# Two-block network: RNN, expert layer, convolution, then a sigmoid column scan

A Trainium2 kernel in raw Bass, and a series of changes to it. Each change is traced through the code, then its result is given.

The kernel first normalizes 64 chunks of `x`: SP loads `XS`, PE transposes, DVE and GpSimd make the statistics, ACT writes `XT`, and PE and ACT move the result into `X`. A software pipeline of slots then runs RNN, expert, convolution and normalization stages for 256 groups, each stage delayed by its entry in `LAG`. Finished rows are spilled to `lt_rows` and reloaded into the two row slots of `XR` for a final scan. There PE adds a `VT` product of the previous column to the `FWST` product already in PSUM, ACT applies a sigmoid into `YS`, DVE adds `YS` to `X`, and SP stores it. The engines are ordered by hand-written semaphore counts such as `y2`, `pre2`, `wx2_ps`, `lr_ld` and `added`.

## The inputs

The reference program's inputs, by name, type and shape:

~~~text
x: float32 [32, 128, 32, 32]
L0_conv_gamma: float32 [128]
L0_conv_beta: float32 [128]
L0_conv_w_in: float32 [256, 128]
L0_conv_b_in: float32 [256]
L0_conv_w_ih: float32 [512, 256]
L0_conv_b_ih: float32 [512]
L0_conv_w_hh: float32 [512, 512]
L0_conv_b_hh: float32 [512]
L0_conv_w_out: float32 [128, 512]
L0_conv_b_out: float32 [128]
L0_ffn_router_w: float32 [128, 8]
L0_ffn_router_b: float32 [8]
L0_ffn_expert_w: float32 [8, 128, 128]
L0_ffn_expert_b: float32 [8, 128]
L1_conv_kernel: float32 [128, 9, 1, 128]
L1_conv_bias: float32 [128]
L1_ffn_W: float32 [128, 128]
L1_ffn_V: float32 [128, 128]
L1_ffn_gamma: float32 [128]
L1_ffn_beta: float32 [128]
~~~

## The kernel

This version passes the check below. Parts that the changes do not touch are left out, as marked.

~~~python
import concourse.bass as bass
from concourse import mybir
from contextlib import ExitStack
F32R = mybir.dt.float32r
F32 = mybir.dt.float32
BF16 = mybir.dt.bfloat16
U32 = mybir.dt.uint32
ALU = mybir.AluOpType
ACT = mybir.ActivationFunctionType
B, C, HH, WW = 32, 128, 32, 32
L = HH * WW
STEPS = 4
TOK = STEPS * B
GROUPS = L // STEPS
PER_ROW = WW // STEPS
IMGS = B // PER_ROW
RIN, RH = 256, 512
KI, KH = RIN // 128, RH // 128
NE = 8
TAPS, PAD = 9, 4
EPS_C, EPS_T, EPS_BN = 1e-6, 1e-5, 1e-5
LAG = dict(z=0, rnn=1, moe=2, put=3, conv=PER_ROW + 3, ln=PER_ROW + 4, wx=PER_ROW + 5)
def stages_in(slot):
    return frozenset(s for s, lag in LAG.items() if 0 <= slot - lag < GROUPS)
def segments():
    pairs = (GROUPS + max(LAG.values()) + 1) // 2
    kind = [(stages_in(2 * p), stages_in(2 * p + 1), stages_in(2 * p + 2)) for p in range(pairs)]
    out = []
    for p in range(pairs):
        if out and kind[p] == kind[out[-1][0]]:
            out[-1][1] += 1
        else:
            out.append([p, 1])
    return [tuple(x) for x in out]
def metaformer(nc, x, w_inT, b_in, w_ihT, b_ih, w_hhT, b_hh, w_outT, b_out, gamma0, beta0,
# ... lines 36 to 38 left out
    with ctx:
        def sb(name, shape, dt=F32):
            return ctx.enter_context(nc.sbuf_tensor(name, shape, dt))
        def sem(name):
            return ctx.enter_context(nc.semaphore(name))
        X = sb("X", [128, B, L])
        XR = sb("XR", [128, 2, L])
        LROW = sb("LROW", [128, 2, WW, B])
        CI = sb("CI", [128, 2, B, WW])
        Y = sb("Y", [128, B, WW])
        WHH = sb("WHH", [128, KH, RH])
        WIH = sb("WIH", [128, KI, RH])
        WIN = sb("WIN", [128, RIN])
        WINS = sb("WINS", [128, RIN])
        WOUT = sb("WOUT", [128, KH, C])
        EWH, EWL = (sb(n, [128, NE * C], F32R) for n in ("EWH", "EWL"))
        RW = sb("RW", [128, NE])
        CW = sb("CW", [128, TAPS * C])
        FW = sb("FW", [128, C])
        FWT = sb("FWT", [128, C])
        VT = sb("VT", [128, C])
        EB = sb("EB", [NE, C])
        RB = sb("RB", [128, NE])
        BIN = sb("BIN", [128, KI])
        ZB = sb("ZB", [128, KI])
        BOUT = sb("BOUT", [128, 1])
        CB = sb("CB", [128, 1])
        G0, B0, G1, B1 = (sb(n, [128, 1]) for n in ("G0", "B0", "G1", "B1"))
        BX = sb("BX", [3 * KH, 128], BF16)
        SEL = sb("SEL", [3 * KH, KH * B], BF16)
        IDRW = sb("IDRW", [128, 128 + NE])
        IDN, RWC = IDRW[:, 0:128], IDRW[:, 128:128 + NE]
        STX = sb("STX", [128, 2, 4, 6])
        MVX = sb("MVX", [128, 4, 4, 2])
        VX, MX0, RX, NX = (sb(n, [128, 4, 4]) for n in ("VX", "MX0", "RX", "NX"))
        IOTA = sb("IOTA", [128, NE])
        NHALF = sb("NHALF", [128, 4])
        WXS = sb("WXS", [128, GROUPS // 2, 6])
# ... lines 77 to 81 left out
        XIN = sb("XIN", [128, 2, TOK])
        TH = sb("TH", [128, KI, TOK])
        INP = sb("INP", [128, 2, KI, TOK])
        HTOK = sb("HTOK", [128, 128])
        H = sb("H", [128, 2, KH, STEPS, B])
        TC = sb("TC", [128, TOK])
        TCH, TCL = (sb(n, [128, TOK], F32R) for n in ("TCH", "TCL"))
        ACC = sb("ACC", [128, C])
        ACC2 = sb("ACC2", [128, C])
        XLT = sb("XLT", [128, C])
        LTOK = sb("LTOK", [128, C])
        T3C = sb("T3C", [128, TOK])
        LC = sb("LC", [128, TOK])
        CC = sb("CC", [128, IMGS, WW + 2 * PAD])
        GP = sb("GP", [128, 128])
        GR = sb("GR", [128, NE])
        GA = sb("GA", [128, NE])
        GB = sb("GB", [128, NE])
        GT = sb("GT", [NE, TOK])
        LG = sb("LG", [128, NE])
        MX = sb("MX", [128, 8])
        IX = sb("IX", [128, 8], U32)
        IXF = sb("IXF", [128, 8])
# ... lines 105 to 109 left out
        bank = [ctx.enter_context(nc.psum_tensor(f"bank{i}", [128, 512], F32)) for i in range(8)]
        bPRE = bank[0:2]
        EPS_BANKS = [bank[2], bank[3]]
        bZ, bC, bT, bM = bank[4], bank[5], bank[6], bank[7]
        WXSF = WXS[:, :, :].rearrange("p t s -> p (t s)")
        BRA = WXSF[0:1, 0:RH]
        BRB = INP[0:1, :, :, :].rearrange("p a k n -> p (a k n)")
        BHI = WXSF[0:1, 512:768].bitcast(BF16)
        BMID = XIN[0:1, :, :].rearrange("p a n -> p (a n)").bitcast(BF16)
        CEN = HTOK
        BLO = TH[0:1, :, :].rearrange("p k n -> p (k n)").bitcast(BF16)
        STAT0 = H[:, 0, :, :, :].rearrange("p k s b -> p (k s b)")[:, 0:64 * 6].rearrange("p (t s) -> p t s", s=6)
        FWS, FWST = T3C, LC
        XS = CI[:, :, :, :].rearrange("p a b w -> p (a b w)").rearrange("p (u n) -> p u n", u=4)
        XT = LROW[:, :, :, :].rearrange("p a w b -> p (a w b)").rearrange("p (u n) -> p u n", u=4)
        EWRAW = Y[:, :, :].rearrange("p b w -> p (b w)")
        XF = X[:, :, :].rearrange("p b l -> p (b l)")
        YS = Y[:, :, :].rearrange("p b w -> p (b w)").rearrange("p (w b) -> p w b", w=WW)
        x_ld = [sem(f"x_ld{i}") for i in range(4)]
        w_ld = sem("w_ld")
        b3_ld = sem("b3_ld")
        consts = sem("consts")
        pool_own, dve_own = sem("pool_own"), sem("dve_own")
        (tin_ps, mvx_ready, rx_ready, xt_ready, tout_ps, x_ready, norm_done, ewc_ps, ewc_sb, mv0_ready, r0_ready, zb_ps, sh0_ready,
# ... lines 134 to 137 left out
        (xin_ready, z_ps, th_ready, inp_ready, pre_ready, tanh_done, ht_ps, h_sb, o_ps, tc_ready, t1_ps, moe_ps,
         mv1_ready, r1_ready, mx_ready, e_ready, g_ready, gt_ps, gt_sb, acc_ps, acc_sb, comb_done, mv2_ready,
         r2_ready, xlt_ready, t23_ps, xl_sb, cc_ready, conv_ps, y_ready, t3c_ready, t4_ps, mv3_ready, r3_ready,
         l_tok, t5_ps, lc_sb, wx_ps, wxs, lrow, spilled, xr_ld) = (sem(n) for n in (
             "xin_ready", "z_ps", "th_ready", "inp_ready", "pre_ready", "tanh_done", "ht_ps", "h_sb", "o_ps", "tc_ready", "t1_ps",
             "moe_ps", "mv1_ready", "r1_ready", "mx_ready", "e_ready", "g_ready", "gt_ps", "gt_sb",
             "acc_ps", "acc_sb", "comb_done", "mv2_ready", "r2_ready", "xlt_ready", "t23_ps", "xl_sb", "cc_ready",
             "conv_ps", "y_ready", "t3c_ready", "t4_ps", "mv3_ready", "r3_ready", "l_tok", "t5_ps", "lc_sb",
             "wx_ps", "wxs", "lrow", "spilled", "xr_ld"))
        (mv4_ready, r4_ready, fws_ready, fwst_ps, fwst_sb, lr_ld, wx2_ps, pre2, y2, added, stored) = (
            sem(n) for n in ("mv4_ready", "r4_ready", "fws_ready", "fwst_ps", "fwst_sb", "lr_ld", "wx2_ps", "pre2",
                             "y2", "added", "stored"))
        stx, mv_own = sem("stx"), sem("mv_own")
        tch_ready, tcl_ready = sem("tch_ready"), sem("tcl_ready")
        (pv1, pv2, pv3, x3_ready, comb, st1, st2, st3, lg, gate, gr_ready, px1, px2) = (sem(n) for n in (
            "pv1", "pv2", "pv3", "x3_ready", "comb", "st1", "st2", "st3", "lg", "gate", "gr_ready", "px1", "px2"))
        SEGS = segments()
        WARM = 384
        ZERO = INP[:, 0, :, :].rearrange("p k n -> p (k n)").bitcast(BF16)
        weights = [(WHH[:, :, :], w_hhT), (WIH[:, :, :], w_ihT), (WIN[:, :], w_inT), (WOUT[:, :, :], w_outT),
                   (EWRAW, expert_w), (RW[:, :], router_w), (CW[:, :], conv_w), (FW[:, :], ffn_w), (VT[:, :], ffn_vT),
                   (EB[:, :], expert_b), (BIN[:, :], b_in), (BOUT[:, :], b_out), (CB[:, :], conv_b),
                   (G0[:, :], gamma0), (B0[:, :], beta0), (G1[:, :], gamma1), (B1[:, :], beta1),
                   (BRA, b_ih), (BRB, b_hh), (RB[:, :], router_b.partition_broadcast(128))]
        W_LD = 16 * len(weights)
        sp_waits, pool_waits, dve_waits = sem("sp_waits"), sem("pool_waits"), sem("dve_waits")
        def wait_first(eng, s, value, count):
            eng.wait_ge(s, value)
            eng.sem_inc(count, 1)
        block = ctx.enter_context(nc.Block())
        def run(body):
            def over(eng):
                for p0, n in SEGS:
                    def pair(p, base):
                        for s in (0, 1):
                            body(p * 2 + s, s, stages_in(base + s), stages_in(base + s + 1))
                    if n == 1:
                        pair(p0, 2 * p0)
                    else:
                        with eng.Fori(p0, p0 + n) as p:
                            pair(p, 2 * p0)
            return over
        CHUNKS = B * L // 512
        def skewed(eng, first, second, lag):
            for t in range(8):
                first(t, t % 4)
                if t >= lag:
                    second(t - lag, (t - lag) % 4)
            with eng.Fori(2, CHUNKS // 4) as k:
                for u in range(4):
                    first(k * 4 + u, u)
                    second(k * 4 + (u - lag), (u - lag) % 4)
            for t in range(CHUNKS - lag, CHUNKS):
                second(t, t % 4)
        @block.sync
        def _(sp):
            def x_chunk(k, u, first=False):
                if not first:
                    wait_first(sp, tin_ps, (k - 1) * 4 + u + 1, sp_waits)
                sp.dma_start(XS[:, u, :], x[bass.ds((k & 15) * 2 + u // 2, 1), :, 512 * (u % 2):512 * (u % 2) + 512
                                            ].rearrange("b c l -> (b c) l")).then_inc(x_ld[u], 16)
# ... lines 199 to 203 left out
            def some_row(r):
                return r & (HH - 1)
            def xr_load(r):
                wait_first(sp, xr_ld, 16 * r, sp_waits)
                sp.dma_start(xr_row(r), x_row(r)).then_inc(xr_ld, 16)
            def xr_row(r):
                return XR[:, bass.ds(r & 1, 1), :].rearrange("p a (b w) -> p (a b) w", b=B)
            def x_row(r):
                return x[:, :, bass.ds(some_row(r) * WW, WW)].rearrange("b c w -> c b w")
            def spill(r):
                wait_first(sp, lrow, PER_ROW * (r + 1), sp_waits)
                wait_first(sp, spilled, 16 * (r + 2), sp_waits)
                sp.dma_start(lt_rows[bass.ds(some_row(r), 1), :, :].rearrange("r c n -> (r c) n"),
                             LROW[:, bass.ds(r & 1, 1), :, :].rearrange("p a w b -> p (a w b)")).then_inc(spilled, 16)
            for r in range(4):
                if r >= 2:
                    wait_first(sp, tc_ready, PER_ROW * (r - 1), sp_waits)
                xr_load(r)
            with sp.Fori(0, HH - 4) as r:
                spill(r)
                wait_first(sp, tc_ready, PER_ROW * (r + 3), sp_waits)
                xr_load(r + 4)
            def lr_load(r):
                wait_first(sp, lr_ld, 16 * r, sp_waits)
                sp.dma_start(XR[:, bass.ds(r & 1, 1), :].rearrange("p a n -> p (a n)"),
                             lt_rows[bass.ds(some_row(r), 1), :, :].rearrange("r c n -> (r c) n")).then_inc(lr_ld, 16)
            for r in range(HH - 4, HH):
                spill(r)
                if r == HH - 4:
                    wait_first(sp, tc_ready, GROUPS, sp_waits)
                    lr_load(0)
                    lr_load(1)
            wait_first(sp, spilled, 16 * (HH + 2), sp_waits)
            def four_rows(q, loads):
                for u in range(loads):
                    wait_first(sp, wx2_ps, 16 * q + 4 * u + 4, sp_waits)
                    lr_load(q * 4 + u + 2)
                wait_first(sp, added, 8 * q + 8, sp_waits)
                sp.dma_start(out[:, :, bass.ds((q & 7) * 4 * WW, 4 * WW)].rearrange("b c l -> c b l"),
                             X[:, :, bass.ds((q & 7) * 4 * WW, 4 * WW)]).then_inc(stored, 16)
            with sp.Fori(0, HH // 4 - 1) as q:
                four_rows(q, 4)
            four_rows(HH // 4 - 1, 2)
            wait_first(sp, stored, 16 * (HH // 4), sp_waits)
        @block.gpsimd
        def _(pool):
            own = [0]
            def link(ins):
                own[0] += 1
                ins.then_inc(pool_own, 1)
                pool.wait_ge(pool_own, own[0])
# ... lines 255 to 270 left out
            def rstd(r, v, mv, eps, ready):
                link(nc.gpsimd.tensor_scalar(v[:, :], mv[:, 1:2], eps, None, ALU.add))
                nc.gpsimd.tensor_tensor(r[:, :], v[:, :], NHALF[:, 0:1], ALU.pow).then_inc(ready, 1)
# ... lines 274 to 286 left out
            def gather(i, s):
                nc.gpsimd.tensor_copy(XIN[:, s, :].rearrange("p (s b) -> p s b", s=STEPS),
                                      X[:, :, bass.ds((i & (GROUPS - 1)) * STEPS, STEPS)].rearrange("p b s -> p s b")
                                      ).then_inc(xin_ready, 1)
# ... lines 291 to 294 left out
            def slot(i, s, on, nxt):
                q, l, n, o = i - LAG["conv"], i - LAG["ln"], i - LAG["put"], i - LAG["moe"]
                if "conv" in on:
                    if "put" in on:
                        pool.wait_ge(xl_sb, n)
                    else:
                        pool.wait_ge(xl_sb, GROUPS)
                    pool.wait_ge(conv_ps, q)
                    pool.wait_ge(y_ready, q)
                    b0 = (q & (PER_ROW - 1)) * IMGS
                    row = (q >> 3) & (HH - 1)
                    nc.gpsimd.tensor_tensor(
                        CC[:, :, PAD:PAD + WW],
                        CI[:, :, :, :].rearrange("p a b w -> p (a b) w")[:, bass.ds((row & 1) * B + b0, IMGS), :],
                        Y[:, bass.ds(b0, IMGS), :], ALU.add).then_inc(cc_ready, 1)
                if "z" in nxt:
                    wait_first(pool, z_ps, i, pool_waits)
# ... lines 312 to 332 left out
                if "conv" in on:
# ... lines 334 to 338 left out
                    t3 = T3C[:, :].rearrange("p (b w) -> p b w", b=IMGS)
                    nc.gpsimd.tensor_tensor(t3, here, Y[:, bass.ds(b0, IMGS), :], ALU.add).then_inc(t3c_ready, 1)
                    wait_first(pool, t3c_ready, q + 1, pool_waits)
                    nc.gpsimd.tensor_copy(here, t3).then_inc(x3_ready, 1)
                if "ln" in on:
                    pool.wait_ge(lc_sb, l + 1)
                    row = (l >> 3) & (HH - 1)
                    wait_first(pool, spilled, 16 * row + 16, pool_waits)
                    nc.gpsimd.tensor_copy(
                        LROW[:, :, :, :].rearrange("p a w b -> p (a w) b")[
                            :, bass.ds((row & 1) * WW, WW), bass.ds((l & (PER_ROW - 1)) * IMGS, IMGS)],
                        LC[:, :].rearrange("p (b w) -> p w b", b=IMGS)).then_inc(lrow, 1)
            run(slot)(pool)
            pool.wait_ge(x3_ready, GROUPS)
            nc.gpsimd.memset(INP[:, 0, :, :], 0.0)
            nc.gpsimd.memset(YS[:, WW - 1, :], 0.0).then_inc(y2, 1)
            pool.wait_ge(mv4_ready, 1)
            rstd(R4, V4, MV4, EPS_BN, r4_ready)
        @block.scalar
        def _(act):
            for dst, src in weights:
                act.dma_start(dst, src).then_inc(w_ld, 16)
            def normed(t, u):
                act.wait_ge(rx_ready, t + 1)
                for j in range(4):
                    last = nc.scalar.activation(XT[:, u, j * 128:(j + 1) * 128], bank[u][:, j * 128:(j + 1) * 128],
                                                ACT.Identity, scale=RX[:, u, j:j + 1], bias=NX[:, u, j:j + 1])
                last.then_inc(xt_ready, 1)
            def evict(t, u):
                act.wait_ge(tout_ps, t + 1)
                nc.scalar.copy(XF[:, bass.ds((t & (CHUNKS - 1)) * 512, 512)], bank[4 + u][:, :]).then_inc(x_ready, 1)
            skewed(act, normed, evict, 2)
            act.wait_ge(b_split, 1)
            for j in range(KH):
                for part, src in enumerate((BHI, BMID, BLO)):
                    act.dma_start(BX[3 * j + part:3 * j + part + 1, :], src[:, j * 128:(j + 1) * 128]).then_inc(b_rows, 16)
            def slot(i, s, on, nxt):
                g, o, n, q, l = i - 1, i - LAG["moe"], i - LAG["put"], i - LAG["conv"], i - LAG["ln"]
                def step(t):
                    if "rnn" in on:
                        act.wait_ge(pre_ready, STEPS * g + t + 1)
                        nc.scalar.activation(HTOK[:, :], bPRE[t % 2][:, 0:128], ACT.Tanh).then_inc(tanh_done, 1)
                    if t == 0 and "put" in on:
                        act.wait_ge(gt_ps, n + 1)
                        nc.scalar.copy(GT[:, :], bM[0:NE, 256:256 + TOK]).then_inc(gt_sb, 1)
                    if "rnn" in on:
                        act.wait_ge(ht_ps, STEPS * g + t + 1)
                        nc.scalar.copy(H[:, 1 - s, :, t, :], bPRE[t % 2][:, 128:256].rearrange("p (k b) -> p k b", k=KH)
                                       ).then_inc(h_sb, 1)
                step(0)
                if "put" in on:
                    act.wait_ge(acc_ps, n + 1)
                    act.wait_ge(t23_ps, n)
                    nc.scalar.copy(ACC[:, :], bT[:, 0:C]).then_inc(acc_sb, 1)
                if "z" in on:
                    act.wait_ge(z_ps, i + 1)
                    act.wait_ge(inp_ready, i)
                    for k in range(KI):
                        last = nc.scalar.activation(TH[:, k, :], bZ[:, k * TOK:(k + 1) * TOK], ACT.Tanh,
# ... lines 398 to 401 left out
                if "conv" in on:
                    act.wait_ge(conv_ps, q + 1)
                    nc.scalar.activation(Y[:, bass.ds((q & (PER_ROW - 1)) * IMGS, IMGS), :],
                                         bC[:, 0:TOK].rearrange("p (b w) -> p b w", b=IMGS), ACT.Relu,
                                         bias=CB[:, 0:1]).then_inc(y_ready, 1)
                if "moe" in on:
                    act.wait_ge(mx_ready, o + 1)
                    nc.scalar.activation(EX[:, :], MX[:, 0:1], ACT.Exp, scale=-1.0, bias=MX[:, 1:2]).then_inc(e_ready, 1)
                step(3)
                if "put" in on:
                    act.wait_ge(t23_ps, n + 1)
                    nc.scalar.copy(X[:, :, bass.ds((n & (GROUPS - 1)) * STEPS, STEPS)].rearrange("p b s -> p s b"),
                                   bC[:, 0:TOK].rearrange("p (s b) -> p s b", s=STEPS))
                    nc.scalar.copy(
                        CI[:, :, :, :].rearrange("p a b w -> p (a b) w")[
                            :, bass.ds(((n >> 3) & 1) * B, B), bass.ds((n & (PER_ROW - 1)) * STEPS, STEPS)
                        ].rearrange("p b s -> p s b"),
                        bC[:, TOK:2 * TOK].rearrange("p (s b) -> p s b", s=STEPS)).then_inc(xl_sb, 1)
                if "ln" in on:
                    act.wait_ge(t5_ps, l + 1)
                    if "wx" in on:
                        act.wait_ge(wx_ps, l)
                        act.wait_ge(lrow, l)
                    nc.scalar.copy(LC[:, :], bC[:, 2 * C:3 * C]).then_inc(lc_sb, 1)
            run(slot)(act)
            act.wait_ge(fwst_sb, 1)
            def row(r, first=False):
                for w in range(WW):
                    if w % 16 == 15 and not (first and w == 15):
                        act.wait_ge(added, 2 * r + w // 16)
                    act.wait_ge(pre2, WW * r + w + 1)
                    nc.scalar.activation(YS[:, w, :], bank[w // 16][:, (w % 16) * B:(w % 16 + 1) * B], ACT.Sigmoid,
                                         bias=SH1[:, 0:1]).then_inc(y2, 1)
            row(0, first=True)
            with act.Fori(1, HH) as r:
                row(r)
        @block.vector
        def _(dve):
            own = [0]
            def link(ins):
                own[0] += 1
                ins.then_inc(dve_own, 1)
                dve.wait_ge(dve_own, own[0])
# ... lines 445 to 447 left out
            link(nc.vector.tensor_tensor(BRB, BRA, BHI[:, :], ALU.subtract))
            link(nc.vector.tensor_copy(BMID[:, :], BRB))
            link(nc.vector.tensor_tensor(BRA, BRB, BMID[:, :], ALU.subtract))
            nc.vector.tensor_copy(BLO[:, :], BRA).then_inc(b_split, 1)
            def over_channels(t, u):
                dve.wait_ge(tin_ps, t + 1)
                for j in range(4):
                    last = nc.vector.bn_stats(STX[:, u % 2, j, :], bank[u][:, j * 128:(j + 1) * 128])
                last.then_inc(stx, 1)
                if not isinstance(t, int) or t >= 4:
                    over_tokens(t - 4, u)
                wait_first(dve, stx, t + 1, dve_waits)
                for j in range(4):
                    last = nc.vector.bn_aggr(MVX[:, u, j, :], STX[:, u % 2, j, :])
                last.then_inc(mv_own, 1)
                dve.wait_ge(mv_own, t + 1)
                nc.vector.tensor_scalar(MX0[:, u, :], MVX[:, u, :, 0], -1.0, None, ALU.mult)
                nc.vector.tensor_scalar(VX[:, u, :], MVX[:, u, :, 1], EPS_C, None, ALU.add).then_inc(mvx_ready, 1)
            def over_tokens(t, u):
                at = t & (CHUNKS - 1)
                dve.wait_ge(x_ready, t + 1)
                nc.vector.bn_stats(STAT0[:, bass.ds(at, 1), :].rearrange("p t s -> p (t s)"),
                                   XF[:, bass.ds(at * 512, 512)]).then_inc(norm_done, 1)
            for t in range(4):
                over_channels(t, t)
            with dve.Fori(1, CHUNKS // 4) as k:
                for u in range(4):
                    over_channels(k * 4 + u, u)
            for t in range(CHUNKS - 4, CHUNKS):
                over_tokens(t, t % 4)
            dve.wait_ge(ewc_ps, 1)
            link(nc.vector.tensor_copy(EWH[:, 0:512], bank[0][:, :]))
            nc.vector.tensor_tensor(EWL[:, 0:512], bank[0][:, :], EWH[:, 0:512], ALU.subtract).then_inc(ewc_sb, 1)
            dve.wait_ge(ewc_ps, 2)
            link(nc.vector.tensor_copy(EWH[:, 512:1024], bank[1][:, :]))
            nc.vector.tensor_tensor(EWL[:, 512:1024], bank[1][:, :], EWH[:, 512:1024], ALU.subtract).then_inc(ewc_sb, 1)
            dve.wait_ge(ewc_ps, 3)
            nc.vector.tensor_copy(RWC, bank[2][:, 0:NE]).then_inc(ewc_sb, 1)
            dve.wait_ge(ewc_ps, 4)
            nc.vector.tensor_copy(FWT[:, :], bank[3][:, 0:C]).then_inc(ewc_sb, 1)
            dve.wait_ge(norm_done, 64)
            nc.vector.bn_aggr(MV0[:, :], STAT0[:, :, :].rearrange("p t s -> p (t s)")).then_inc(mv0_ready, 1)
# ... lines 490 to 494 left out
            dve.wait_ge(zb_ps, 1)
            nc.vector.tensor_tensor(ZB[:, :], bank[7][:, 0:KI], BIN[:, :], ALU.add).then_inc(zb_ready, 1)
            dve.wait_ge(consts, 14)
            def slot(i, s, on, nxt):
                o, n, l, w = i - LAG["moe"], i - LAG["put"], i - LAG["ln"], i - LAG["wx"]
                if "moe" in on:
# ... lines 501 to 505 left out
                    nc.vector.scalar_tensor_tensor(
                        TC[:, :].rearrange("p (s b) -> p s b", s=STEPS), bM[:, 0:TOK].rearrange("p (s b) -> p s b", s=STEPS),
                        BOUT[:, 0:1], src.rearrange("p b s -> p s b"), ALU.add, ALU.add).then_inc(tc_ready, 1)
                if "z" in on:
                    dve.wait_ge(th_ready, i + 1)
# ... lines 511 to 515 left out
                def experts(es):
                    for e in es:
                        src = EPS_BANKS[e // 4][:, (e % 4) * C:(e % 4 + 1) * C]
                        acc = (ACC, ACC2)[e % 2]
                        if e >= 2:
                            dve.wait_ge(comb, NE * n + e - 1)
                        if e == 1:
                            ins = nc.vector.tensor_scalar(ACC2[:, :], src, GR[:, 1:2], None, ALU.mult)
                        else:
                            ins = nc.vector.scalar_tensor_tensor(acc[:, :], src, GR[:, e:e + 1], acc[:, :], ALU.mult, ALU.add)
                        ins.then_inc(comb, 1)
# ... lines 527 to 538 left out
                if "put" in on:
                    experts(range(4, NE))
                    dve.wait_ge(comb, NE * n + NE)
                    nc.vector.tensor_tensor(ACC[:, :], ACC[:, :], ACC2[:, :], ALU.add).then_inc(comb_done, 1)
                if "ln" in on:
                    dve.wait_ge(r3_ready, l + 1)
                    nc.vector.tensor_scalar(LTOK[:, :], bT[:, 256:256 + C], MV3[:, 0:1], R3[:, 0:1],
                                            ALU.subtract, ALU.mult).then_inc(l_tok, 1)
                if "put" in on:
                    dve.wait_ge(comb_done, n + 1)
                    nc.vector.bn_stats(ST2[:, :], ACC[:, :]).then_inc(st2, 1)
                    wait_first(dve, st2, n + 1, dve_waits)
                    nc.vector.bn_aggr(MV2[:, :], ST2[:, :]).then_inc(mv2_ready, 1)
# ... lines 552 to 586 left out
                if "wx" in on and s != LAG["wx"] % 2:
                    dve.wait_ge(wx_ps, w + 1)
                    nc.vector.bn_stats(WXS[:, bass.ds((w >> 1) & (GROUPS // 2 - 1), 1), :].rearrange("p t s -> p (t s)"),
                                       bZ[:, 256:256 + 2 * TOK]).then_inc(wxs, 1)
            run(slot)(dve)
            dve.wait_ge(wxs, GROUPS // 2)
            nc.vector.bn_aggr(MV4[:, :], WXS[:, :, :].rearrange("p t s -> p (t s)")).then_inc(mv4_ready, 1)
            dve.wait_ge(r4_ready, 1)
            link(nc.vector.tensor_tensor(SC1[:, :], G1[:, :], R4[:, :], ALU.mult))
            nc.vector.tensor_scalar(FWS[:, :], FW[:, :], SC1[:, 0:1], None, ALU.mult).then_inc(fws_ready, 1)
            link(nc.vector.tensor_tensor(TMP1[:, :], MV4[:, 0:1], SC1[:, :], ALU.mult))
            link(nc.vector.tensor_tensor(SH1[:, :], B1[:, :], TMP1[:, :], ALU.subtract))
            dve.wait_ge(fwst_ps, 1)
            nc.vector.tensor_copy(FWST[:, :], bank[7][:, 0:C]).then_inc(fwst_sb, 1)
            with dve.Fori(0, HH) as r:
                for h in range(2):
                    dve.wait_ge(y2, WW * r + 16 * (h + 1) + 1)
                    here = X[:, :, bass.ds((r & (HH - 1)) * WW + 16 * h, 16)]
                    nc.vector.tensor_tensor(here, here, YS[:, 16 * h:16 * h + 16, :].rearrange("p w b -> p b w"),
                                            ALU.add).then_inc(added, 1)
        @block.tensor
        def _(pe):
            mm = nc.tensor.matmul
            pe.wait_ge(consts, 1)
            def tokens(t, u):
                pe.wait_ge(x_ld[u], 16 * (t // 4 + 1) if isinstance(t, int) else 4 * (t - u) + 16)
                if not isinstance(t, int) or t >= 4:
                    pe.wait_ge(xt_ready, t - 3)
                for j in range(4):
                    last = nc.tensor.transpose(bank[u][:, j * 128:(j + 1) * 128], XS[:, u, j * 128:(j + 1) * 128],
                                               IDN)
                last.then_inc(tin_ps, 1)
            def channels(t, u):
                pe.wait_ge(xt_ready, t + 1)
                if not isinstance(t, int) or t >= 4:
                    pe.wait_ge(x_ready, t - 3)
                for j in range(4):
                    last = nc.tensor.transpose(bank[4 + u][:, j * 128:(j + 1) * 128], XT[:, u, j * 128:(j + 1) * 128],
                                               IDN)
                last.then_inc(tout_ps, 1)
# ... lines 627 to 630 left out
            for h in range(2):
                mm(bank[h][:, :], CEN[:, :], EWRAW[:, 512 * h:512 * h + 512], start=True, stop=True).then_inc(ewc_ps, 1)
            mm(bank[2][:, 0:NE], CEN[:, :], RW[:, :], start=True, stop=True).then_inc(ewc_ps, 1)
            nc.tensor.transpose(bank[3][:, 0:C], FW[:, :], IDN).then_inc(ewc_ps, 1)
            pe.wait_ge(ewc_sb, 4)
            pe.wait_ge(sh0_ready, 1)
# ... lines 637 to 642 left out
            def slot(i, s, on, nxt):
                g, o, n = i - 1, i - LAG["moe"], i - LAG["put"]
                q, l, w = i - LAG["conv"], i - LAG["ln"], i - LAG["wx"]
                def inputs(t, par):
                    pre = bPRE[t % 2]
                    mm(pre[:, 0:128], SEL[:, :], BX[:, :], start=True, stop=False, skip_group_check=True)
                    for k in range(KI):
                        for j in range(KH):
                            mm(pre[B * j:B * j + B, 0:128], INP[:, par, k, t * B:(t + 1) * B],
                               WIH[:, k, j * 128:(j + 1) * 128], start=False, stop=False, skip_group_check=True)
# ... lines 653 to 683 left out
                if "put" in on:
                    pe.wait_ge(gt_sb, n + 1)
                    mm(bT[:, 0:C], GT[:, :], EB[:, :], start=False, stop=True, skip_group_check=True).then_inc(acc_ps, 1)
                if "moe" in on:
                    pe.wait_ge(h_sb, STEPS * (o + 1))
                    for k in range(KH):
                        last = mm(bM[:, 0:TOK], WOUT[:, k, :], H[:, s, k, :, :].rearrange("p s b -> p (s b)"),
                                  start=(k == 0), stop=(k == KH - 1))
                    last.then_inc(o_ps, 1)
                step(1)
                if "ln" in on:
                    if "put" in on:
                        pe.wait_ge(acc_sb, n + 1)
                    pe.wait_ge(t3c_ready, l + 1)
                    nc.tensor.transpose(bT[:, 256:256 + C], T3C[:, :], IDN).then_inc(t4_ps, 1)
                if "conv" in on:
                    pe.wait_ge(cc_ready, q + 1)
                    if "ln" in on:
                        pe.wait_ge(lc_sb, l)
                def expert_part(p):
                    h, k = p // 3, p % 3
                    tok, w4 = ((TCH, EWH), (TCH, EWL), (TCL, EWH))[k]
                    return mm(EPS_BANKS[h][:, :], tok[:, :], w4[:, 512 * h:512 * h + 512], start=(k == 0), stop=(k == 2))
                def taps(a, b):
                    for k in range(a, b):
                        last = mm(bC[:, 0:TOK].rearrange("p (b w) -> p b w", b=IMGS), CW[:, k * C:(k + 1) * C],
                                  CC[:, :, k:k + WW], start=(k == 0), stop=(k == TAPS - 1))
                    return last
                if "conv" in on:
# ... lines 713 to 730 left out
                if "wx" in on:
# ... lines 732 to 736 left out
                    half = TOK * ((s + LAG["wx"]) % 2)
                    mm(bZ[:, 256 + half:256 + half + TOK], FWT[:, :], LC[:, :], start=True, stop=True).then_inc(wx_ps, 1)
                if "ln" in on:
                    if "conv" in on:
                        pe.wait_ge(y_ready, q + 1)
                    pe.wait_ge(l_tok, l + 1)
                    nc.tensor.transpose(bC[:, 2 * C:3 * C], LTOK[:, :], IDN).then_inc(t5_ps, 1)
                if "put" in on:
                    pe.wait_ge(xlt_ready, n + 1)
                    if "conv" in on:
                        pe.wait_ge(y_ready, q + 1)
                    nc.tensor.transpose(bC[:, 0:C], ACC[:, :], IDN)
                    nc.tensor.transpose(bC[:, C:2 * C], XLT[:, :], IDN).then_inc(t23_ps, 1)
            run(slot)(pe)
            pe.wait_ge(fws_ready, 1)
            nc.tensor.transpose(bank[7][:, 0:C], FWS[:, :], IDN).then_inc(fwst_ps, 1)
            pe.wait_ge(fwst_sb, 1)
            def inputs(r, quarter):
                pe.wait_ge(lr_ld, 16 * (r + 1))
                at = 8 * B * (quarter % 2)
                src = XR[:, :, :].rearrange("p a (w b) -> p (a w) b", b=B)
                mm(bank[quarter // 2][:, at:at + 8 * B].rearrange("p (w b) -> p w b", b=B), FWST[:, :],
                   src[:, bass.ds((r & 1) * WW + 8 * quarter, 8), :],
                   start=(quarter % 2 == 0), stop=True, skip_group_check=True).then_inc(wx2_ps, 1)
            inputs(0, 0)
            inputs(0, 1)
            def zeros(cols):
                mm(bank[6][:, 0:cols], ZERO[:, 0:128], ZERO[:, 0:cols], start=True, stop=True)
            def row(r, last_row):
                for w in range(WW):
                    pe.wait_ge(y2, WW * r + w + 1)
                    mm(bank[w // 16][:, (w % 16) * B:(w % 16 + 1) * B], VT[:, :], YS[:, (w - 1) % WW, :],
                       start=False, stop=True, skip_group_check=True).then_inc(pre2, 1)
                    if w in (4, 8):
                        inputs(r, 2 + w // 8)
                    elif w in (20, 24) and not last_row:
                        inputs(r + 1, w // 8 - 2)
                    else:
                        zeros(512)
                        zeros(512)
                    zeros(WARM)
            with pe.Fori(0, HH - 1) as r:
                row(r, False)
            row(HH - 1, True)
def kernel(x, L0_conv_gamma, L0_conv_beta, L0_conv_w_in, L0_conv_b_in, L0_conv_w_ih, L0_conv_b_ih, L0_conv_w_hh,
           L0_conv_b_hh, L0_conv_w_out, L0_conv_b_out, L0_ffn_router_w, L0_ffn_router_b, L0_ffn_expert_w,
           L0_ffn_expert_b, L1_conv_kernel, L1_conv_bias, L1_ffn_W, L1_ffn_V, L1_ffn_gamma, L1_ffn_beta):
    import numpy as np
    import concourse.bacc as bacc
    from concourse.bass_utils import run_bass_kernel_spmd
    def parts(w):
        w = np.asarray(w)
        return w.reshape(-1, 128, w.shape[-1]).transpose(1, 0, 2)
    def col(v):
        return np.asarray(v).reshape(-1, 128).T
    def row(v):
        return np.asarray(v).reshape(1, -1)
# ... lines 794 to 807 left out
    for name, a in ins.items():
        a = np.ascontiguousarray(a)
        arrays[f"in_{name}"] = a
        args[name] = nc.dram_tensor(f"in_{name}", a.shape, mybir.dt.from_np(a.dtype), kind="ExternalInput").ap()
    lt_rows = nc.dram_tensor("lt_rows", (HH, C, L), F32).ap()
    out = nc.dram_tensor("out", (B, C, L), F32, kind="ExternalOutput").ap()
# ... lines 814 to 817 left out
~~~

## The check

Each version is built for the chip and then run in the instruction-level simulator with its race detector on. The run must end, and the outputs must be finite and agree with the reference within bounds. A version can fail by a data race (a PSUM bank conflict among them), a semaphore race, a deadlock, NaN or inf, wrong values, a read of memory that it has not written, or a refusal by the build. The simulator fills memory that was never written with NaN and refuses most reads of bytes that still belong to an earlier tile.

## Change 1, to the kernel above

~~~diff
--- before.py
+++ after.py
@@ -152,7 +152,8 @@
         (pv1, pv2, pv3, x3_ready, comb, st1, st2, st3, lg, gate, gr_ready, px1, px2) = (sem(n) for n in (
             "pv1", "pv2", "pv3", "x3_ready", "comb", "st1", "st2", "st3", "lg", "gate", "gr_ready", "px1", "px2"))
         SEGS = segments()
-        WARM = 384
+        HB = B // 2
+        WARM = 512
         ZERO = INP[:, 0, :, :].rearrange("p k n -> p (k n)").bitcast(BF16)
         weights = [(WHH[:, :, :], w_hhT), (WIH[:, :, :], w_ihT), (WIN[:, :], w_inT), (WOUT[:, :, :], w_outT),
                    (EWRAW, expert_w), (RW[:, :], router_w), (CW[:, :], conv_w), (FW[:, :], ffn_w), (VT[:, :], ffn_vT),
@@ -236,7 +237,7 @@
             wait_first(sp, spilled, 16 * (HH + 2), sp_waits)
             def four_rows(q, loads):
                 for u in range(loads):
-                    wait_first(sp, wx2_ps, 16 * q + 4 * u + 4, sp_waits)
+                    wait_first(sp, wx2_ps, 32 * q + 8 * u + 8, sp_waits)
                     lr_load(q * 4 + u + 2)
                 wait_first(sp, added, 8 * q + 8, sp_waits)
                 sp.dma_start(out[:, :, bass.ds((q & 7) * 4 * WW, 4 * WW)].rearrange("b c l -> c b l"),
@@ -351,7 +352,8 @@
             run(slot)(pool)
             pool.wait_ge(x3_ready, GROUPS)
             nc.gpsimd.memset(INP[:, 0, :, :], 0.0)
-            nc.gpsimd.memset(YS[:, WW - 1, :], 0.0).then_inc(y2, 1)
+            for hf in range(2):
+                nc.gpsimd.memset(YS[:, WW - 1, hf * HB:(hf + 1) * HB], 0.0).then_inc(y2, 1)
             pool.wait_ge(mv4_ready, 1)
             rstd(R4, V4, MV4, EPS_BN, r4_ready)
         @block.scalar
@@ -429,9 +431,11 @@
                 for w in range(WW):
                     if w % 16 == 15 and not (first and w == 15):
                         act.wait_ge(added, 2 * r + w // 16)
-                    act.wait_ge(pre2, WW * r + w + 1)
-                    nc.scalar.activation(YS[:, w, :], bank[w // 16][:, (w % 16) * B:(w % 16 + 1) * B], ACT.Sigmoid,
-                                         bias=SH1[:, 0:1]).then_inc(y2, 1)
+                    for hf in range(2):
+                        act.wait_ge(pre2, 2 * (WW * r + w) + hf + 1)
+                        nc.scalar.activation(YS[:, w, hf * HB:(hf + 1) * HB],
+                                             bank[2 * (w // 16) + hf][:, (w % 16) * HB:(w % 16 + 1) * HB], ACT.Sigmoid,
+                                             bias=SH1[:, 0:1]).then_inc(y2, 1)
             row(0, first=True)
             with act.Fori(1, HH) as r:
                 row(r)
@@ -600,7 +604,7 @@
             nc.vector.tensor_copy(FWST[:, :], bank[7][:, 0:C]).then_inc(fwst_sb, 1)
             with dve.Fori(0, HH) as r:
                 for h in range(2):
-                    dve.wait_ge(y2, WW * r + 16 * (h + 1) + 1)
+                    dve.wait_ge(y2, 2 * (WW * r + 16 * (h + 1)) + 2)
                     here = X[:, :, bass.ds((r & (HH - 1)) * WW + 16 * h, 16)]
                     nc.vector.tensor_tensor(here, here, YS[:, 16 * h:16 * h + 16, :].rearrange("p w b -> p b w"),
                                             ALU.add).then_inc(added, 1)
@@ -751,30 +755,28 @@
             pe.wait_ge(fws_ready, 1)
             nc.tensor.transpose(bank[7][:, 0:C], FWS[:, :], IDN).then_inc(fwst_ps, 1)
             pe.wait_ge(fwst_sb, 1)
-            def inputs(r, quarter):
+            def inputs(r, h, hf, part):
                 pe.wait_ge(lr_ld, 16 * (r + 1))
-                at = 8 * B * (quarter % 2)
                 src = XR[:, :, :].rearrange("p a (w b) -> p (a w) b", b=B)
-                mm(bank[quarter // 2][:, at:at + 8 * B].rearrange("p (w b) -> p w b", b=B), FWST[:, :],
-                   src[:, bass.ds((r & 1) * WW + 8 * quarter, 8), :],
-                   start=(quarter % 2 == 0), stop=True, skip_group_check=True).then_inc(wx2_ps, 1)
-            inputs(0, 0)
-            inputs(0, 1)
-            def zeros(cols):
-                mm(bank[6][:, 0:cols], ZERO[:, 0:128], ZERO[:, 0:cols], start=True, stop=True)
+                mm(bank[2 * h + hf][:, 8 * part * HB:8 * (part + 1) * HB].rearrange("p (w b) -> p w b", b=HB), FWST[:, :],
+                   src[:, bass.ds((r & 1) * WW + 16 * h + 8 * part, 8), hf * HB:(hf + 1) * HB],
+                   start=True, stop=True, skip_group_check=True).then_inc(wx2_ps, 1)
+            for hf in range(2):
+                for part in range(2):
+                    inputs(0, 0, hf, part)
             def row(r, last_row):
                 for w in range(WW):
-                    pe.wait_ge(y2, WW * r + w + 1)
-                    mm(bank[w // 16][:, (w % 16) * B:(w % 16 + 1) * B], VT[:, :], YS[:, (w - 1) % WW, :],
-                       start=False, stop=True, skip_group_check=True).then_inc(pre2, 1)
-                    if w in (4, 8):
-                        inputs(r, 2 + w // 8)
-                    elif w in (20, 24) and not last_row:
-                        inputs(r + 1, w // 8 - 2)
-                    else:
-                        zeros(512)
-                        zeros(512)
-                    zeros(WARM)
+                    h, t = w // 16, w % 16
+                    for hf in range(2):
+                        pe.wait_ge(y2, 2 * (WW * r + w) + hf + 1)
+                        mm(bank[2 * h + hf][:, t * HB:(t + 1) * HB], VT[:, :], YS[:, (w - 1) % WW, hf * HB:(hf + 1) * HB],
+                           start=False, stop=True, skip_group_check=True).then_inc(pre2, 1)
+                        if w in (4, 6):
+                            inputs(r, 1, hf, w // 2 - 2)
+                        elif w in (20, 22) and not last_row:
+                            inputs(r + 1, 0, hf, w // 2 - 10)
+                        else:
+                            mm(bank[6][:, 0:WARM], ZERO[:, 0:128], ZERO[:, 0:WARM], start=True, stop=True)
             with pe.Fori(0, HH - 1) as r:
                 row(r, False)
             row(HH - 1, True)
~~~

The change splits the final scan over rows into two batch halves, each with its own PSUM banks and semaphore steps, and issues one zero matmul of 512 columns per half. Two things are to be checked: whether the `wx2_ps` counts in `four_rows` cover every read of an `XR` row before `lr_load` overwrites it, and whether both parts written by `inputs` remain accumulable when the `VT` matmuls add to them.

`inputs` adds 1 to `wx2_ps` per call, and a row takes two values each of `h`, `hf` and `part`, so 8 calls. Four with `h` 0 run ahead of the row, and four with `h` 1 run at `w` 4 and 6. `lr_load(q * 4 + u + 2)` waits for 32q + 8u + 8, which is 8 for each of rows 0 to 4q + u. Every read of the row that held the same `XR` slot is counted.

In each `bank[2 * h + hf]`, part 0 fills columns 0 to 127 and part 1 columns 128 to 255, both with `start=True`. The PSUM page of the Trainium skill says that such a matmul clears the written-bits of the whole 2 KiB bank on the quadrants it writes, and leaves the data. Part 1 comes second and covers all 128 partitions, so part 0's bits are cleared.

The `VT` matmuls for `t` 0 to 7 land there with `start=False`, find clear bits and overwrite. The `FWST` product is lost for `w` 0 to 7 and 16 to 23 of every row, and the wrong `YS` reaches `X` and `out`.

Verdict: it gives wrong values.

Result: the version gave wrong values.

~~~text
output 0 (32, 128, 32, 32): relative error 9.250e-02 (under 2e-2 is asked for); farthest at (11, 88, 29, 16): 0.7977449893951416 for 1.7243692874908447
~~~

## Change 2, to the kernel above

~~~diff
--- before.py
+++ after.py
@@ -119,9 +119,9 @@
         CEN = HTOK
         BLO = TH[0:1, :, :].rearrange("p k n -> p (k n)").bitcast(BF16)
         STAT0 = H[:, 0, :, :, :].rearrange("p k s b -> p (k s b)")[:, 0:64 * 6].rearrange("p (t s) -> p t s", s=6)
-        FWS, FWST = T3C, LC
+        FWS, FWST = T3C, ACC
         XS = CI[:, :, :, :].rearrange("p a b w -> p (a b w)").rearrange("p (u n) -> p u n", u=4)
-        XT = LROW[:, :, :, :].rearrange("p a w b -> p (a w b)").rearrange("p (u n) -> p u n", u=4)
+        XT = XR[:, :, :].rearrange("p a n -> p (a n)").rearrange("p (u n) -> p u n", u=4)
         EWRAW = Y[:, :, :].rearrange("p b w -> p (b w)")
         XF = X[:, :, :].rearrange("p b l -> p (b l)")
         YS = Y[:, :, :].rearrange("p b w -> p (b w)").rearrange("p (w b) -> p w b", w=WW)
~~~

The change places `FWST` in `ACC` instead of `LC`, and places `XT`, the normalized chunks of the first phase, in `XR` instead of `LROW`. Two things are to be checked: whether every read of `XT` by `channels` is complete before the first `xr_load` writes `XR`, and whether every earlier use of `ACC` is complete before the vector engine writes `FWST`.

`XT` is four slots of 512 columns, now the 2048 columns of `XR`. ACT writes slot `u` in `normed(t, u)` and PE reads it in `channels`. `xr_load(0)` writes `XR` row slot 0, which is `XT` slots 0 and 1, behind `wait_first(sp, xr_ld, 16 * r, sp_waits)`, a wait for 0.

The gate in `x_chunk` is `tin_ps`, which `tokens` raises once per chunk, 64 times in all. For the last chunk, `k` 15 and `u` 3, it waits for 60, so PE need not have run `tokens(60)`, whose output `normed` turns into chunk 60. Chunks 60 and 61 may then still have to be written into slots 0 and 1 and read by `channels`. The DMA of row 0 and ACT's write of chunk 60 touch the same bytes with no order between them, so either can destroy the other's data.

For `ACC`, the last `nc.tensor.transpose(bC[:, 0:C], ACC[:, :], IDN)` precedes the `FWS` transpose on PE. The skill's TensorE page has matmuls complete in program order, and DVE waits for `fwst_ps` before writing `FWST`. That place holds; the race on `XR` remains.

Verdict: it fails with a data race.

Result: the version failed with a data race.

~~~text
RaceCondition: Single-core race (core 0)
WRITE(XR) without proper synchronization with prior op WRITE(XR) which is Activation instruction #299, but this WRITE is only synchronized with Activation instructions through #297. The current op is SDMA packets on HWDGE queue of SP (qSPDynamicHW) engines 0,1,2,3,4,5,6,7,8,9,10,11,12,13,14,15 (#64 on engine 0).
Prior Instruction I-1314 : ACT Activation wait:S[rx_ready]>=R[Activation_tmp_1311] out=[dt.float32@XR_set:[[2048, 128], [1, 128]]] in=[dt.float32@bank0_set:[[512, 128], [1, 128]], dt.float32@NX_set:[[16, 128], [1, 1]], dt.float32@RX_set:[[16, 128], [1, 1]], 0] func=ActivationFunctionType.Identity 
[cut]
~~~

## Change 3, to the kernel above

This one passes the check and is taken as given; later changes start from it.

~~~diff
--- before.py
+++ after.py
@@ -152,7 +152,8 @@
         (pv1, pv2, pv3, x3_ready, comb, st1, st2, st3, lg, gate, gr_ready, px1, px2) = (sem(n) for n in (
             "pv1", "pv2", "pv3", "x3_ready", "comb", "st1", "st2", "st3", "lg", "gate", "gr_ready", "px1", "px2"))
         SEGS = segments()
-        WARM = 384
+        HB = B // 2
+        WARM = 512
         ZERO = INP[:, 0, :, :].rearrange("p k n -> p (k n)").bitcast(BF16)
         weights = [(WHH[:, :, :], w_hhT), (WIH[:, :, :], w_ihT), (WIN[:, :], w_inT), (WOUT[:, :, :], w_outT),
                    (EWRAW, expert_w), (RW[:, :], router_w), (CW[:, :], conv_w), (FW[:, :], ffn_w), (VT[:, :], ffn_vT),
~~~

## Change 4, on top of change 3

~~~diff
--- before.py
+++ after.py
@@ -352,7 +352,8 @@
             run(slot)(pool)
             pool.wait_ge(x3_ready, GROUPS)
             nc.gpsimd.memset(INP[:, 0, :, :], 0.0)
-            nc.gpsimd.memset(YS[:, WW - 1, :], 0.0).then_inc(y2, 1)
+            for hf in range(2):
+                nc.gpsimd.memset(YS[:, WW - 1, hf * HB:(hf + 1) * HB], 0.0).then_inc(y2, 1)
             pool.wait_ge(mv4_ready, 1)
             rstd(R4, V4, MV4, EPS_BN, r4_ready)
         @block.scalar
@@ -430,9 +431,11 @@
                 for w in range(WW):
                     if w % 16 == 15 and not (first and w == 15):
                         act.wait_ge(added, 2 * r + w // 16)
-                    act.wait_ge(pre2, WW * r + w + 1)
-                    nc.scalar.activation(YS[:, w, :], bank[w // 16][:, (w % 16) * B:(w % 16 + 1) * B], ACT.Sigmoid,
-                                         bias=SH1[:, 0:1]).then_inc(y2, 1)
+                    for hf in range(2):
+                        act.wait_ge(pre2, 2 * (WW * r + w) + hf + 1)
+                        nc.scalar.activation(YS[:, w, hf * HB:(hf + 1) * HB],
+                                             bank[2 * (w // 16) + hf][:, (w % 16) * HB:(w % 16 + 1) * HB], ACT.Sigmoid,
+                                             bias=SH1[:, 0:1]).then_inc(y2, 1)
             row(0, first=True)
             with act.Fori(1, HH) as r:
                 row(r)
@@ -455,8 +458,6 @@
                 for j in range(4):
                     last = nc.vector.bn_stats(STX[:, u % 2, j, :], bank[u][:, j * 128:(j + 1) * 128])
                 last.then_inc(stx, 1)
-                if not isinstance(t, int) or t >= 4:
-                    over_tokens(t - 4, u)
                 wait_first(dve, stx, t + 1, dve_waits)
                 for j in range(4):
                     last = nc.vector.bn_aggr(MVX[:, u, j, :], STX[:, u % 2, j, :])
@@ -469,13 +470,7 @@
                 dve.wait_ge(x_ready, t + 1)
                 nc.vector.bn_stats(STAT0[:, bass.ds(at, 1), :].rearrange("p t s -> p (t s)"),
                                    XF[:, bass.ds(at * 512, 512)]).then_inc(norm_done, 1)
-            for t in range(4):
-                over_channels(t, t)
-            with dve.Fori(1, CHUNKS // 4) as k:
-                for u in range(4):
-                    over_channels(k * 4 + u, u)
-            for t in range(CHUNKS - 4, CHUNKS):
-                over_tokens(t, t % 4)
+            skewed(dve, over_channels, over_tokens, 4)
             dve.wait_ge(ewc_ps, 1)
             link(nc.vector.tensor_copy(EWH[:, 0:512], bank[0][:, :]))
             nc.vector.tensor_tensor(EWL[:, 0:512], bank[0][:, :], EWH[:, 0:512], ALU.subtract).then_inc(ewc_sb, 1)
@@ -601,7 +596,7 @@
             nc.vector.tensor_copy(FWST[:, :], bank[7][:, 0:C]).then_inc(fwst_sb, 1)
             with dve.Fori(0, HH) as r:
                 for h in range(2):
-                    dve.wait_ge(y2, WW * r + 16 * (h + 1) + 1)
+                    dve.wait_ge(y2, 2 * (WW * r + 16 * (h + 1)) + 2)
                     here = X[:, :, bass.ds((r & (HH - 1)) * WW + 16 * h, 16)]
                     nc.vector.tensor_tensor(here, here, YS[:, 16 * h:16 * h + 16, :].rearrange("p w b -> p b w"),
                                             ALU.add).then_inc(added, 1)
@@ -699,6 +694,10 @@
                     nc.tensor.transpose(bT[:, 256:256 + C], T3C[:, :], IDN).then_inc(t4_ps, 1)
                 if "conv" in on:
                     pe.wait_ge(cc_ready, q + 1)
+                    if "put" in on:
+                        pe.wait_ge(xl_sb, n)
+                    else:
+                        pe.wait_ge(xl_sb, GROUPS)
                     if "ln" in on:
                         pe.wait_ge(lc_sb, l)
                 def expert_part(p):
@@ -752,30 +751,27 @@
             pe.wait_ge(fws_ready, 1)
             nc.tensor.transpose(bank[7][:, 0:C], FWS[:, :], IDN).then_inc(fwst_ps, 1)
             pe.wait_ge(fwst_sb, 1)
-            def inputs(r, quarter):
+            def inputs(r, h, hf):
                 pe.wait_ge(lr_ld, 16 * (r + 1))
-                at = 8 * B * (quarter % 2)
                 src = XR[:, :, :].rearrange("p a (w b) -> p (a w) b", b=B)
-                mm(bank[quarter // 2][:, at:at + 8 * B].rearrange("p (w b) -> p w b", b=B), FWST[:, :],
-                   src[:, bass.ds((r & 1) * WW + 8 * quarter, 8), :],
-                   start=(quarter % 2 == 0), stop=True, skip_group_check=True).then_inc(wx2_ps, 1)
-            inputs(0, 0)
-            inputs(0, 1)
-            def zeros(cols):
-                mm(bank[6][:, 0:cols], ZERO[:, 0:128], ZERO[:, 0:cols], start=True, stop=True)
+                mm(bank[2 * h + hf][:, 0:16 * HB].rearrange("p (w b) -> p w b", b=HB), FWST[:, :],
+                   src[:, bass.ds((r & 1) * WW + 16 * h, 16), hf * HB:(hf + 1) * HB],
+                   start=True, stop=True, skip_group_check=True).then_inc(wx2_ps, 1)
+            inputs(0, 0, 0)
+            inputs(0, 0, 1)
             def row(r, last_row):
                 for w in range(WW):
-                    pe.wait_ge(y2, WW * r + w + 1)
-                    mm(bank[w // 16][:, (w % 16) * B:(w % 16 + 1) * B], VT[:, :], YS[:, (w - 1) % WW, :],
-                       start=False, stop=True, skip_group_check=True).then_inc(pre2, 1)
-                    if w in (4, 8):
-                        inputs(r, 2 + w // 8)
-                    elif w in (20, 24) and not last_row:
-                        inputs(r + 1, w // 8 - 2)
-                    else:
-                        zeros(512)
-                        zeros(512)
-                    zeros(WARM)
+                    h, t = w // 16, w % 16
+                    for hf in range(2):
+                        pe.wait_ge(y2, 2 * (WW * r + w) + hf + 1)
+                        mm(bank[2 * h + hf][:, t * HB:(t + 1) * HB], VT[:, :], YS[:, (w - 1) % WW, hf * HB:(hf + 1) * HB],
+                           start=False, stop=True, skip_group_check=True).then_inc(pre2, 1)
+                        if w == 4 + 2 * hf:
+                            inputs(r, 1, hf)
+                        elif w == 20 + 2 * hf and not last_row:
+                            inputs(r + 1, 0, hf)
+                        else:
+                            mm(bank[6][:, 0:WARM], ZERO[:, 0:128], ZERO[:, 0:WARM], start=True, stop=True)
             with pe.Fori(0, HH - 1) as r:
                 row(r, False)
             row(HH - 1, True)
~~~

The change splits the final scan into batch halves, fills each bank with one `inputs` matmul, drives the first-phase statistics through `skewed`, and adds `xl_sb` waits before the convolution. Two things are to be checked: whether `over_channels` still overwrites `VX` and `MX0` only after their previous readers finish, and whether each `start=True` in `inputs` leaves intact all sums its bank still needs.

`over_channels(t, u)` starts with `dve.wait_ge(tin_ps, t + 1)`. On PE, `tokens(t, u)` for `t` of 4 or more also waits for `xt_ready` t - 3, which `normed(t - 4)` raises. That call waited for `rx_ready` t - 3, the signal that `RX` and `NX`, the values formed from chunk t - 4's `VX` and `MX0`, are written. So slot `u` has been read when chunk t overwrites it, without the `x_ready` wait in `over_tokens`, whose call moved behind it.

Each `inputs` call fills all 256 used columns of `bank[2 * h + hf]` at once. `inputs(r, 1, 0)` follows `y2` 64r + 9, which is two memsets plus all 64r sigmoids of earlier rows and seven more. `inputs(r + 1, 0, 0)` follows 64r + 41, beyond the 32 sigmoids of the first half row. For `hf` 1 the counts are 5 higher. Row 0's calls follow `fwst_sb`, which DVE raises after its last expert reads of banks 2 and 3. The cleared sums have been consumed, and `VT` accumulates on set bits.

`wx2_ps` gains 4 per row, matching `16 * q + 4 * u + 4`. PE's `xl_sb` waits follow `cc_ready`, before which GpSimd passed the same waits, so they cannot park.

Verdict: it passes the check.

Result: the version passed the check.
